# Slot assignment for the last two token groups moved from GpSimd to VectorE, with a double-buffered slot index and a separate semaphore for the final scatter

A Trainium2 kernel in raw Bass, reviewed for correctness before it was run.

## The reference

~~~python
import numpy as np
import jax
import jax.numpy as jnp
def _softmax(x, axis=-1):
    return jax.nn.softmax(x, axis=axis)
def _gelu(x):
    return jax.nn.gelu(x, approximate=True)
def _silu(x):
    return jax.nn.silu(x)
def _sigmoid(x):
    return jax.nn.sigmoid(x)
def _layernorm(x, axis=-1, eps=1e-05):
    m = jnp.mean(x, axis=axis, keepdims=True)
    v = jnp.var(x, axis=axis, keepdims=True)
    return (x - m) / jnp.sqrt(v + eps)
def _scatter_add(tgt, idx, src, axis=0):
    return tgt.at[idx].add(src)
def _segment_sum(src, seg, n):
    return jax.ops.segment_sum(src, seg, n)
kernel_name = 'mk_xattn_ffn_d1_seqx_r4_040e11'
def setup_inputs(seed: int=0):
    np.random.seed(seed)
    _w = jnp.asarray
    def _rec_inputs():
        import jax
        import jax.numpy as jnp
        _rk = jax.random.key(seed)
        x = -0.0002928 + 1 * jax.random.normal(jax.random.fold_in(_rk, 1), (128, 128, 256), jnp.float32)
        _lenS = 128 - jax.random.randint(jax.random.fold_in(_rk, 7), (128,), 0, max(1, 128 // 4) + 1, jnp.int32)
        _lenS2 = 128 - jax.random.randint(jax.random.fold_in(_rk, 8), (128,), 0, max(1, 128 // 4) + 1, jnp.int32)
        _ctx_1024P = jax.random.normal(jax.random.fold_in(_rk, 11), (128, 16, 256), jnp.float32)
        _ctx_1024c = jax.random.dirichlet(jax.random.fold_in(_rk, 511), 0.3 * jnp.ones((16,), jnp.float32), (128, 128))
        _ctx_1024t = jnp.einsum('bsk,bkd->bsd', _ctx_1024c, _ctx_1024P)
        _ctx_1024t = _ctx_1024t * jax.lax.rsqrt(jnp.mean(jnp.square(_ctx_1024t)) + 1e-12) * 0.953939
        ctx_1024 = 4.13588e-05 + 0.999923 * (_ctx_1024t + 0.3 * jax.random.normal(jax.random.fold_in(_rk, 611), (128, 128, 256), jnp.float32))
        return (x, ctx_1024)
    x, ctx_1024 = _rec_inputs()
    def _L0_xattn_setup():
        import jax, jax.numpy as jnp
        import numpy as np
        HIDDEN = 256
        NUM_HEADS = 16
        HEAD_DIM = HIDDEN // NUM_HEADS
        SCALE = 1.0 / float(np.sqrt(HEAD_DIM))
        key = jax.random.key(seed)
        ks = jax.random.split(key, 10)
        B, SQ, SKV = (2, 512, 1024)
        init = 0.02
        return {'query_states': jax.random.normal(ks[0], (B, SQ, HIDDEN), dtype=jnp.float32), 'key_value_states': jax.random.normal(ks[1], (B, SKV, HIDDEN), dtype=jnp.float32), 'Wq': jax.random.normal(ks[2], (HIDDEN, HIDDEN), dtype=jnp.float32) * init, 'bq': jnp.zeros((HIDDEN,), dtype=jnp.float32), 'Wk': jax.random.normal(ks[3], (HIDDEN, HIDDEN), dtype=jnp.float32) * init, 'bk': jnp.zeros((HIDDEN,), dtype=jnp.float32), 'Wv': jax.random.normal(ks[4], (HIDDEN, HIDDEN), dtype=jnp.float32) * init, 'bv': jnp.zeros((HIDDEN,), dtype=jnp.float32), 'Wo': jax.random.normal(ks[5], (HIDDEN, HIDDEN), dtype=jnp.float32) * init, 'bo': jnp.zeros((HIDDEN,), dtype=jnp.float32)}
    _L0_xattn_all = _L0_xattn_setup()
    _L0_xattn_in = {k: v for k, v in _L0_xattn_all.items() if k in ('Wq', 'bq', 'Wk', 'bk', 'Wv', 'bv', 'Wo', 'bo')}
    del _L0_xattn_all
    def _L0_ffn_setup():
        import jax, jax.numpy as jnp
        import numpy as np
        B, K, D = (128, 32, 256)
        E = 32
        H = int(D * 0.25)
        def _rsqrt_uniform(key, shape, d):
            bound = d ** (-0.5)
            return jax.random.uniform(key, shape, jnp.float32, -bound, bound)
        key = jax.random.key(seed)
        ks = jax.random.split(key, 7)
        return {'x': jax.random.normal(ks[0], (B, K, D), jnp.float32), 'router_w': _rsqrt_uniform(ks[1], (E, D), D), 'router_b': _rsqrt_uniform(ks[2], (E,), D), 'weights1': _rsqrt_uniform(ks[3], (E, D, H), H), 'bias1': _rsqrt_uniform(ks[4], (E, H), H), 'weights2': _rsqrt_uniform(ks[5], (E, H, D), D), 'bias2': _rsqrt_uniform(ks[6], (E, D), D)}
    _L0_ffn_all = _L0_ffn_setup()
    _L0_ffn_in = {k: v for k, v in _L0_ffn_all.items() if k in ('router_w', 'router_b', 'weights1', 'bias1', 'weights2', 'bias2')}
    del _L0_ffn_all
    return {'x': x, 'ctx_1024': ctx_1024, 'L0_xattn_Wq': _L0_xattn_in['Wq'], 'L0_xattn_bq': _L0_xattn_in['bq'], 'L0_xattn_Wk': _L0_xattn_in['Wk'], 'L0_xattn_bk': _L0_xattn_in['bk'], 'L0_xattn_Wv': _L0_xattn_in['Wv'], 'L0_xattn_bv': _L0_xattn_in['bv'], 'L0_xattn_Wo': _L0_xattn_in['Wo'], 'L0_xattn_bo': _L0_xattn_in['bo'], 'L0_ffn_router_w': _L0_ffn_in['router_w'], 'L0_ffn_router_b': _L0_ffn_in['router_b'], 'L0_ffn_weights1': _L0_ffn_in['weights1'], 'L0_ffn_bias1': _L0_ffn_in['bias1'], 'L0_ffn_weights2': _L0_ffn_in['weights2'], 'L0_ffn_bias2': _L0_ffn_in['bias2']}
def reference(x, ctx_1024, L0_xattn_Wq, L0_xattn_bq, L0_xattn_Wk, L0_xattn_bk, L0_xattn_Wv, L0_xattn_bv, L0_xattn_Wo, L0_xattn_bo, L0_ffn_router_w, L0_ffn_router_b, L0_ffn_weights1, L0_ffn_bias1, L0_ffn_weights2, L0_ffn_bias2):
    import jax
    import jax.numpy as jnp
    def _L0_xattn_ref(query_states, key_value_states, Wq, bq, Wk, bk, Wv, bv, Wo, bo):
        import jax, jax.numpy as jnp
        import numpy as np
        HIDDEN = 256
        NUM_HEADS = 16
        HEAD_DIM = HIDDEN // NUM_HEADS
        SCALE = 1.0 / float(np.sqrt(HEAD_DIM))
        B, SQ, _ = query_states.shape
        _, SKV, _ = key_value_states.shape
        q = query_states @ Wq.T + bq
        k = key_value_states @ Wk.T + bk
        v = key_value_states @ Wv.T + bv
        q = q.reshape(B, SQ, NUM_HEADS, HEAD_DIM).transpose(0, 2, 1, 3) * SCALE
        k = k.reshape(B, SKV, NUM_HEADS, HEAD_DIM).transpose(0, 2, 1, 3)
        v = v.reshape(B, SKV, NUM_HEADS, HEAD_DIM).transpose(0, 2, 1, 3)
        scores = jnp.einsum('bhqd,bhkd->bhqk', q, k)
        attn = jax.nn.softmax(scores, axis=-1)
        ctx = jnp.einsum('bhqk,bhkd->bhqd', attn, v)
        ctx = ctx.transpose(0, 2, 1, 3).reshape(B, SQ, HIDDEN)
        return ctx @ Wo.T + bo
    def _L0_ffn_ref(x, router_w, router_b, weights1, bias1, weights2, bias2):
        import jax, jax.numpy as jnp
        import numpy as np
        B, K, D = (128, 32, 256)
        E = 32
        H = int(D * 0.25)
        def _rsqrt_uniform(key, shape, d):
            bound = d ** (-0.5)
            return jax.random.uniform(key, shape, jnp.float32, -bound, bound)
        b, k, d = x.shape
        x_flat = x.reshape(-1, d)
        n = x_flat.shape[0]
        logits = x_flat @ router_w.T + router_b
        routed_idx = jnp.argmax(logits, axis=-1)
        def expert_mlp(w1, b1, w2, b2):
            h = jax.nn.relu(x_flat @ w1 + b1)
            return jax.nn.relu(h @ w2 + b2)
        y_all = jax.vmap(expert_mlp)(weights1, bias1, weights2, bias2)
        out_flat = y_all[routed_idx, jnp.arange(n)]
        return out_flat.reshape(b, k, d)
    x = x + _L0_xattn_ref(_layernorm(x, axis=-1), ctx_1024, L0_xattn_Wq, L0_xattn_bq, L0_xattn_Wk, L0_xattn_bk, L0_xattn_Wv, L0_xattn_bv, L0_xattn_Wo, L0_xattn_bo)
    x = x + _L0_ffn_ref(_layernorm(x, axis=-1), L0_ffn_router_w, L0_ffn_router_b, L0_ffn_weights1, L0_ffn_bias1, L0_ffn_weights2, L0_ffn_bias2)
    return x
_drawn_inputs = setup_inputs
def setup_inputs(seed=0):
    import zlib
    import numpy as np
    out = dict(_drawn_inputs(seed))
    spreads = {'L0_xattn_bq': (0.0, 0.8),
     'L0_xattn_bk': (0.0, 0.8),
     'L0_xattn_bv': (0.0, 0.1),
     'L0_xattn_bo': (0.0, 0.1)}
    factors = {'L0_xattn_Wq': 6.776, 'L0_xattn_Wk': 6.384, 'L0_ffn_bias1': 5.772}
    for name, (base, spread) in spreads.items():
        noise = np.random.default_rng([zlib.crc32(name.encode()), seed]).standard_normal(out[name].shape)
        drawn = base * np.exp(spread * noise) if base else spread * noise
        out[name] = jnp.asarray(drawn.astype(out[name].dtype))
    for name, factor in factors.items():
        out[name] = (out[name] * factor).astype(out[name].dtype)
    return out
~~~

## The kernel before

This version passed the check below.

Parts that the change does not touch are left out, as marked.

~~~python
from contextlib import ExitStack
import numpy as np
import concourse.bass as bass
from concourse import mybir
F32 = mybir.dt.float32
F32R = mybir.dt.float32r
BF16 = mybir.dt.bfloat16
I32 = mybir.dt.int32
U32 = mybir.dt.uint32
ALU = mybir.AluOpType
ACT = mybir.ActivationFunctionType
AX = mybir.AxisListType
P = 128
HD = 16
QB = 4
ROW = 260
COL_TOKEN, COL_EXPERT, COL_MEAN, COL_RSTD = 256, 257, 258, 259
NOWHERE = 1 << 30
EPS = 1e-5
RING = 20
GP = 2
W1R = 10
W1C = 192
LAG = 6
DEEP = 4
AT_ONCE = 8
FIRST_PAGES = 40
SCALE = HD ** -0.5
HI_LO = ((0, 0), (0, 1), (1, 0))
ROUND = 1.5 * 2.0 ** 30
C_IDENT, C_TRI, C_MASK, C_SEL, C_DOWN, C_TOKEN, C_ONE = 0, 128, 256, 258, 262, 294, 298
C_ALL = 299
def constants():
    c = np.zeros((P, C_ALL), np.float32)
    p = np.arange(P)
    c[:, C_IDENT:C_IDENT + P] = np.eye(P)
    c[:, C_TRI:C_TRI + P] = p[:, None] < p[None, :]
    c[:, C_MASK:C_MASK + 2] = p[:, None] // HD % 2 == np.arange(2)
    c[:, C_SEL:C_SEL + 4] = -1.0 * (p[:, None] % 32 == np.arange(4))
    c[:, C_DOWN:C_DOWN + 32] = 32 - np.arange(32)
    c[:, C_TOKEN:C_TOKEN + QB] = p[:, None] + P * np.arange(QB)
    c[64, C_ONE] = 1.0
    return c
def build(nc, x, ctxT, wq, wk, wv, wo, bq, bk, bv, bo, wr, rb, w1, w2, consts, out):
    NB = x.shape[0]
    D = x.shape[2]
    NQ = NB // QB
    E = wr.shape[2]
    HID = w2.shape[0] - 1
    TOKENS = NB * P
    PAGES = -(-(TOKENS // P + E) // RING) * RING
    x_q = x.rearrange("(q b) t d -> q t b d", b=QB)
    out_rows = out.rearrange("b t d -> (b t) d")
    pages = nc.dram_tensor("pages", (PAGES * P, ROW), F32).ap()
    page_view = pages.rearrange("(n p) c -> p n c", p=P)
    ctx = ExitStack()
    with ctx:
        def sb(name, shape, dt=F32):
            return ctx.enter_context(nc.sbuf_tensor(name, [P] + shape, dt))
        def ps(name):
            return ctx.enter_context(nc.psum_tensor(name, [P, 512], F32))
        def sem(name):
            return ctx.enter_context(nc.semaphore(name))
# ... lines 64 to 75 left out
        xs = sb("xs", [4, QB, D])
        row = sb("row", [4, QB, ROW])
        xn, xn2 = sb("xn", [QB, D]), sb("xn2", [QB, D])
        xnT = sb("xnT", [2, 2, QB * P], F32R)
# ... lines 80 to 86 left out
        kTh = kT.bitcast(BF16).rearrange("p a c (t w) -> p a c t w", w=2)[:, :, :, :, 1]
        arena = sb("arena", [8192])
        pt = arena[:, 0:4096].rearrange("p (a g i k) -> p a g i k", a=2, g=4, i=4)
        vs = arena[:, 4096:8192].rearrange("p (a u h d) -> p a u h d", a=2, u=QB, h=16)
        wraw = arena[:, 0:6 * D].rearrange("p (w i d) -> p w i d", w=3, i=2)
        mx, mxT = sb("mx", [P], BF16), sb("mxT", [P], BF16)
        tr, inv, nrm, aT = sb("tr", [512]), sb("inv", [16]), sb("nrm", [2 * P]), sb("aT", [2, P])
        st1, ag1, rs1, nm1 = sb("st1", [QB, 6]), sb("ag1", [2, QB, 2]), sb("rs1", [2, QB]), sb("nm1", [2, QB])
        sq2 = sb("sq2", [2])
        lgs, lg = sb("lgs", [P]), sb("lg", [QB, E])
        top, eq, idx = sb("top", [QB]), sb("eq", [QB, E]), sb("idx", [QB])
        hot = sb("hot", [QB, E], BF16)
        rks, fits, slots_old = sb("rks", [(QB + 1) * E]), sb("fits", [QB, E]), sb("slots_old", [QB, E])
        rank, total = rks[:, 0:QB * E].rearrange("p (u e) -> p u e", u=QB), rks[:, QB * E:(QB + 1) * E]
        room, nxt, fresh, need, zer = (sb(n, [E]) for n in ("room", "nxt", "fresh", "need", "zer"))
        run = sb("run", [2, E])
        ends, step_d, grew, shift_d = (sb(n, [E]) for n in ("ends", "step_d", "grew", "shift_d"))
        t1 = sb("t1", [QB, E])
        slot, slot_i = sb("slot", [QB]), sb("slot_i", [QB], U32)
        tok, expert = sb("tok", [QB]), sb("expert", [QB])
        empty = sb("empty", [ROW])
        w2s = sb("w2s", [E, D])
        w1s = qk[:, 0:E * (2 * HID + 1)].rearrange("p (e h) -> p e h", e=E)
        pr = arena[:, 0:RING * ROW].rearrange("p (n c) -> p n c", c=ROW)
        at_pn = RING * ROW
        pn = arena[:, at_pn:at_pn + DEEP * D].rearrange("p (n c) -> p n c", c=D)
        at_pT = at_pn + DEEP * D
        pnT = arena[:, at_pT:at_pT + DEEP * 2 * P].rearrange("p (n t) -> p n t", n=DEEP)
        at_hT = at_pT + DEEP * 2 * P
        hT = arena[:, at_hT:at_hT + DEEP * P].rearrange("p (n t) -> p n t", n=DEEP)
        at_tab = at_hT + DEEP * P
        table = arena[0:1, at_tab:at_tab + PAGES].bitcast(I32)
        w1p = xs[:, :, :, :].rearrange("p q u d -> p (q u d)")[:, 0:W1R * W1C].rearrange("p (n c) -> p n c", c=W1C)
        own_expert = "the program writes 0 or an expert's number, 0 to E - 1, into every row of every page"
        sc = [ps(f"sc{g}") for g in range(4)]
        mb = [ps("m0"), ps("m1")]
        pA, pB = ps("pA"), ps("pB")
        m1h = mb[1][:, :].bitcast(BF16)
        names = """ld_c0 ld_c1 ld_cst ld_wk ld_wq ld_wv ld_b ld_wo ld_wr ld_w1 ld_w2 fill fill0 fill1 fill2 fill3
          pool_init dve_init cst_ready mask_ready wk_hi wq_hi wv_hi wk_lo wq_lo wv_lo w2_zero ex_init
          bvT_done bvT_out bo_done bo_out rbT_done rbp_out rb4_out
          S_done T_done PV_done O_done V_done proj_done mxT_done xnT_done xn2T_done lg_done lgT_done rk_done
          exp_out V_out proj_out xnT_out xn2T_out lgs_out rk_out xn_out xn2_out
          max_out mxT_out tr_out inv_out nrm_out aT_out x2_out sq_out stat1_out agg1_out xnTl_out
          lg_out top_out eq_out pick_out idx_out hot_out scan_out slot_out
          var1_out pow1_out mr1_out rstd1_out mean2_out sq2_out eps2_out var2_out pow2_out rstd2_out
          ctx_hi ctx_out xb_out tok_out expert_out meta_out
          need_out big_out fresh_out ends_out over_out fits_out old_out
          noff_out step_out fresh_slots all_slots grew_out shift_out nxt_old room_out nxt_out own_slots slot_int
          scattered table_in
          w1_out pn_out pT_done h_done y_done pT_out h_out po_out""".split()
        names += [f"ld_x{k}_{u}" for k in range(4) for u in range(QB)]
        names += [f"page_in{g}" for g in range(RING // GP)] + [f"wrote{g}" for g in range(RING // GP)]
        S = {n: sem(n) for n in names}
        def after(eng, name, per, q, k):
            eng.wait_ge(S[name], q * per + k + 1)
        block = ctx.enter_context(nc.Block())
        def live(q):
            return 0 <= q < NQ
        def back(s, u, n):
            d, v = divmod(u - n, QB)
            return s + d, v
        def proj_bank(q, n):
            return (pA, pB, mb[0], mb[1])[n] if q == 0 else pA
        def xnT_bank(q, h):
            return sc[2 + h] if q == 0 else pA
        def chunk_of(s, u):
            return (s + 2, 0) if u == 3 else (s + 1, u + 1)
        @block.sync
        def _(sp):
            def load_x(q, u):
                sp.dma_start(xs[:, q % 4, u], x[q * QB + u]).then_inc(S[f"ld_x{q % 4}_{u}"], 16)
            def load_ctx(q, c):
                if q >= 1:
                    after(sp, "ctx_out", 1, q - 1, 0)
                sp.dma_start(cT[:, c], ctxT[q, :, c]).then_inc(S[f"ld_c{c}"], 16)
            load_ctx(0, 0)
            load_ctx(0, 1)
            sp.dma_start(wraw[:, 1], wk).then_inc(S["ld_wk"], 16)
            for u in range(QB):
                load_x(0, u)
            sp.dma_start(cst[:, :], consts).then_inc(S["ld_cst"], 16)
            sp.dma_start(wraw[:, 2], wv).then_inc(S["ld_wv"], 16)
            sp.dma_start(wraw[:, 0], wq).then_inc(S["ld_wq"], 16)
            for dst, src in ((bq_s[:, :], bq), (bk_s[:, :], bk), (bv_s[:, :], bv), (bo_s[:, :], bo), (rb_s[:, :], rb)):
                sp.dma_start(dst, src).then_inc(S["ld_b"], 16)
            sp.dma_start(wo_s[:, :, :], wo).then_inc(S["ld_wo"], 16)
            for u in range(QB):
                load_x(1, u)
            sp.dma_start(wr_s[:, :, :], wr).then_inc(S["ld_wr"], 16)
            load_ctx(1, 0)
            load_ctx(1, 1)
# ... lines 179 to 182 left out
            for u in range(QB):
                load_x(3, u)
            sp.wait_ge(S["pool_init"], 6)
            sp.dma_start(page_view[:, 0:FIRST_PAGES, :],
                         empty[:, :].unsqueeze(1).to_broadcast([P, FIRST_PAGES, ROW])).then_inc(S["fill"], 16)
            load_ctx(3, 0)
            load_ctx(3, 1)
            for q in range(NQ):
                for u in range(QB):
                    after(sp, "x2_out", 4, q, u)
                    if u == 3 and q >= 2:
                        after(sp, "scattered", 64, q - 2, 63)
                    if live(q + 4):
                        load_x(q + 4, u)
                    n = FIRST_PAGES + 4 * q + u
                    if n < PAGES:
                        sp.dma_start(page_view[:, n, :], empty[:, :]).then_inc(S[f"fill{q % 4}"], 16)
                    if u == 3 and live(q + 4):
                        load_ctx(q + 4, 0)
                    if u == 0 and q >= 1 and live(q + 3):
                        load_ctx(q + 3, 1)
                if q == 1:
                    sp.dma_start(w2s[64:P, :, :], empty[64:P, 0:D].unsqueeze(1).to_broadcast([64, E, D])).then_inc(S["w2_zero"], 16)
                if q == 5:
                    sp.wait_ge(S["w2_zero"], 16)
                    sp.dma_start(w2s[0:HID + 1, :, :], w2).then_inc(S["ld_w2"], 16)
            after(sp, "T_done", 16, NQ - 1, 15)
            sp.dma_start(w1s, w1).then_inc(S["ld_w1"], 16)
            sp.wait_ge(S["scattered"], 64 * NQ)
            with nc.allow_non_contiguous_dma(reason="one word of each page"):
                sp.dma_start(table, pages.rearrange("(n p) c -> n p c", p=P)[:, 0, COL_EXPERT:COL_EXPERT + 1]
                             .rearrange("n c -> c n").bitcast(I32)).then_inc(S["table_in"], 16)
            for n in range(0, PAGES, GP):
                g = n % RING // GP
                if n >= RING:
                    sp.wait_ge(S[f"wrote{g}"], n // RING * (16 * GP))
                for k in range(GP):
                    sp.dma_start(pr[:, g * GP + k, :], page_view[:, n + k, :]).then_inc(S[f"page_in{g}"], 16)
            for g in range(RING // GP):
                sp.wait_ge(S[f"wrote{g}"], 16 * GP * (PAGES // RING))
        @block.gpsimd
        def _(pool):
            pool.memset(half[:, :], -0.5).then_inc(S["pool_init"], 1)
            pool.memset(mx[:, :], 0.0).then_inc(S["pool_init"], 1)
            for a in range(2):
                ins = pool.memset(vs[:, a, :, :, HD:2 * HD], 1.0)
            ins.then_inc(S["pool_init"], 1)
            pool.memset(empty[:, :], 0.0).then_inc(S["pool_init"], 1)
            pool.memset(room[:, :], 0.0)
            pool.memset(nxt[:, :], 0.0).then_inc(S["pool_init"], 1)
            pool.wait_ge(S["pool_init"], 5)
            pool.memset(empty[:, COL_TOKEN:COL_TOKEN + 1].bitcast(I32), NOWHERE).then_inc(S["pool_init"], 1)
            pool.wait_ge(S["pool_init"], 6)
            last_slot, last_token = pool.to_reg(PAGES * P - 1), pool.to_reg(TOKENS - 1)
            def rstd1(q):
                r, m, g = rs1[:, q % 2, :], nm1[:, q % 2, :], ag1[:, q % 2]
                after(pool, "agg1_out", 4, q, 3)
                if q >= 2:
                    after(pool, "xn_out", 2, q - 2, 1)
                pool.tensor_scalar(r, g[:, :, 1], EPS, None, ALU.add).then_inc(S["var1_out"], 1)
                after(pool, "var1_out", 1, q, 0)
                pool.tensor_tensor(r, r, half[:, :], ALU.pow).then_inc(S["pow1_out"], 1)
                after(pool, "pow1_out", 1, q, 0)
                pool.tensor_tensor(m, g[:, :, 0], r, ALU.mult).then_inc(S["mr1_out"], 1)
                after(pool, "mr1_out", 1, q, 0)
                pool.tensor_scalar(m, m, -1.0, None, ALU.mult).then_inc(S["rstd1_out"], 1)
            def rstd2(q, h):
                r, m = row[:, q % 4, 2 * h:2 * h + 2, COL_RSTD], row[:, q % 4, 2 * h:2 * h + 2, COL_MEAN]
                after(pool, "sq_out", 4, q, 2 * h + 1)
                pool.tensor_scalar(m, m, -1.0 / D, None, ALU.mult).then_inc(S["mean2_out"], 1)
                pool.tensor_scalar(r, r, EPS, None, ALU.add).then_inc(S["eps2_out"], 1)
                after(pool, "mean2_out", 2, q, h)
                pool.tensor_tensor(sq2[:, :], m, m, ALU.mult).then_inc(S["sq2_out"], 1)
                after(pool, "sq2_out", 2, q, h)
                after(pool, "eps2_out", 2, q, h)
                pool.tensor_tensor(r, r, sq2[:, :], ALU.subtract).then_inc(S["var2_out"], 1)
                after(pool, "var2_out", 2, q, h)
                pool.tensor_tensor(r, r, half[:, 0:2], ALU.pow).then_inc(S["pow2_out"], 1)
                after(pool, "pow2_out", 2, q, h)
                pool.tensor_tensor(m, m, r, ALU.mult).then_inc(S["rstd2_out"], 1)
            def add_bo(q):
                if q == 0:
                    pool.wait_ge(S["bo_out"], 1)
                after(pool, "xn_out", 2, q, 1)
                pool.tensor_tensor(xs[:, q % 4], xs[:, q % 4], bo_s[:, :].unsqueeze(1).to_broadcast([P, QB, D]),
                                   ALU.add).then_inc(S["xb_out"], 1)
            def split(q):
                for c in range(2):
# ... lines 271 to 274 left out
                after(pool, "ctx_hi", 1, q, 0)
                pool.tensor_tensor(cLo[:, q % 2], cT[:, :, :], cHi[:, q % 2].bitcast(F32), ALU.subtract).then_inc(S["ctx_out"], 1)
            def meta(q):
                if q == 0:
                    pool.wait_ge(S["ld_cst"], 16)
                    pool.tensor_copy(tok[:, :], cst[:, C_TOKEN:C_TOKEN + QB]).then_inc(S["tok_out"], 1)
                after(pool, "idx_out", 1, q, 0)
                pool.tensor_scalar(expert[:, :], idx[:, :], -1.0, float(E), ALU.mult, ALU.add).then_inc(S["expert_out"], 1)
                after(pool, "tok_out", 1, q, 0)
                pool.tensor_copy(row[:, q % 4, :, COL_TOKEN].bitcast(I32), tok[:, :])
                after(pool, "expert_out", 1, q, 0)
                pool.tensor_copy(row[:, q % 4, :, COL_EXPERT].bitcast(I32), expert[:, :]).then_inc(S["meta_out"], 1)
                pool.tensor_scalar(tok[:, :], tok[:, :], float(QB * P), None, ALU.add).then_inc(S["tok_out"], 1)
            def each(t):
                return t[:, :].unsqueeze(1).to_broadcast([P, QB, E])
            def fresh_pages(q):
                after(pool, "rk_out", 1, q, 0)
                pool.tensor_tensor(need[:, :], total, room[:, :], ALU.subtract).then_inc(S["need_out"], 1)
                after(pool, "need_out", 1, q, 0)
                pool.tensor_scalar(fresh[:, :], need[:, :], (P - 1.0) / 2, ROUND, ALU.add, ALU.add).then_inc(S["big_out"], 1)
                after(pool, "big_out", 1, q, 0)
                pool.tensor_scalar(fresh[:, :], fresh[:, :], ROUND, None, ALU.subtract).then_inc(S["fresh_out"], 1)
                pool.tensor_tensor(fits[:, :, :], rank, each(room), ALU.subtract).then_inc(S["over_out"], 1)
                after(pool, "fresh_out", 1, q, 0)
                pool.tensor_tensor(ends[:, :], fresh[:, :], room[:, :], ALU.add).then_inc(S["ends_out"], 1)
                after(pool, "over_out", 1, q, 0)
                pool.tensor_scalar(fits[:, :, :], fits[:, :, :], 0.0, None, ALU.is_ge).then_inc(S["fits_out"], 1)
                pool.tensor_tensor(slots_old[:, :, :], rank, each(nxt), ALU.add).then_inc(S["old_out"], 1)
            def place(q):
                after(pool, "scan_out", 1, q, 0)
                after(pool, "ends_out", 1, q, 0)
                pool.tensor_tensor(step_d[:, :], run[:, q % 2, :], ends[:, :], ALU.subtract).then_inc(S["noff_out"], 1)
                pool.tensor_scalar(grew[:, :], fresh[:, :], 1.0, None, ALU.min).then_inc(S["grew_out"], 1)
                after(pool, "noff_out", 1, q, 0)
                pool.tensor_tensor(step_d[:, :], step_d[:, :], nxt[:, :], ALU.subtract).then_inc(S["step_out"], 1)
                pool.tensor_tensor(room[:, :], ends[:, :], total, ALU.subtract).then_inc(S["room_out"], 1)
                after(pool, "step_out", 1, q, 0)
                after(pool, "fits_out", 1, q, 0)
                pool.tensor_tensor(t1[:, :, :], fits[:, :, :], each(step_d), ALU.mult).then_inc(S["fresh_slots"], 1)
                pool.tensor_tensor(nxt[:, :], nxt[:, :], total, ALU.add).then_inc(S["nxt_old"], 1)
                after(pool, "fresh_slots", 1, q, 0)
                after(pool, "old_out", 1, q, 0)
                pool.tensor_tensor(t1[:, :, :], t1[:, :, :], slots_old[:, :, :], ALU.add).then_inc(S["all_slots"], 1)
                after(pool, "grew_out", 1, q, 0)
                pool.tensor_tensor(shift_d[:, :], grew[:, :], step_d[:, :], ALU.mult).then_inc(S["shift_out"], 1)
                after(pool, "all_slots", 1, q, 0)
                pool.tensor_tensor(t1[:, :, :], t1[:, :, :], hot[:, :, :], ALU.mult).then_inc(S["own_slots"], 1)
                after(pool, "shift_out", 1, q, 0)
                after(pool, "nxt_old", 1, q, 0)
                pool.tensor_tensor(nxt[:, :], nxt[:, :], shift_d[:, :], ALU.add).then_inc(S["nxt_out"], 1)
            def slots_as_integers(q):
                if q >= 1:
                    pool.wait_ge(S["scattered"], q * 64)
                after(pool, "slot_out", 1, q, 0)
                pool.tensor_copy(slot_i[:, :], slot[:, :]).then_inc(S["slot_int"], 1)
            def scatter(q):
                if q == 0:
                    pool.wait_ge(S["fill"], 16)
                if FIRST_PAGES + 4 * q < PAGES:
                    pool.wait_ge(S[f"fill{q % 4}"], q // 4 * 64 + 64)
                after(pool, "slot_int", 1, q, 0)
                after(pool, "meta_out", 1, q, 0)
                for u in range(QB):
                    pool.indirect_dma_start(
                        pages, bass.IndirectOffsetOnAxis(slot_i[:, u:u + 1], 0), row[:, q % 4, u, :], None,
                        bounds_check=last_slot, oob_is_err=False).then_inc(S["scattered"], 16)
            split(0)
            rstd1(0)
            split(1)
            for s in range(-1, NQ + 3):
                if live(s - 1):
                    rstd2(s - 1, 0)
                if live(s - 3):
                    place(s - 3)
                if live(s + 2):
                    rstd1(s + 2)
                if s >= 0 and live(s + 2):
                    split(s + 2)
                if live(s - 3):
                    slots_as_integers(s - 3)
                if live(s + 1):
                    add_bo(s + 1)
                if live(s - 3):
                    if live(s - 1):
                        after(pool, "sq_out", 4, s - 1, 3)
                    scatter(s - 3)
                if live(s - 1):
                    rstd2(s - 1, 1)
                if live(s - 2):
                    meta(s - 2)
                    fresh_pages(s - 2)
            for n in range(PAGES):
                r = n % RING
                after(pool, "po_out", 1, n, 0)
                pool.indirect_dma_start(
                    out_rows, bass.IndirectOffsetOnAxis(pr[:, r, COL_TOKEN:COL_TOKEN + 1].bitcast(U32), 0),
                    pr[:, r, 0:D], None, bounds_check=last_token, oob_is_err=False).then_inc(S[f"wrote{r // GP}"], 16)
        @block.scalar
        def _(act):
            act.wait_ge(S["ld_wk"], 16)
            act.activation(wqkv[:, 1, 0], wraw[:, 1], ACT.Copy).then_inc(S["wk_hi"], 1)
            act.wait_ge(S["ld_wv"], 16)
            act.activation(wqkv[:, 2, 0], wraw[:, 2], ACT.Copy).then_inc(S["wv_hi"], 1)
            act.wait_ge(S["ld_wq"], 16)
            act.activation(wqkv[:, 0, 0], wraw[:, 0], ACT.Copy, scale=SCALE).then_inc(S["wq_hi"], 1)
            def norm1(q, u):
                after(act, "rstd1_out", 1, q, 0)
                ins = act.activation(xn[:, u, :], xs[:, q % 4, u, :], ACT.Identity,
                                     scale=rs1[:, q % 2, u:u + 1], bias=nm1[:, q % 2, u:u + 1])
                if u % 2:
                    ins.then_inc(S["xn_out"], 1)
            def norm2(q, u):
                after(act, "rstd2_out", 2, q, u // 2)
                if u == 0:
                    after(act, "sq_out", 4, q, 2)
                ins = act.activation(xn2[:, u, :], row[:, q % 4, u, 0:D], ACT.Identity,
                                     scale=row[:, q % 4, u, COL_RSTD:COL_RSTD + 1],
                                     bias=row[:, q % 4, u, COL_MEAN:COL_MEAN + 1])
                if u % 2:
                    ins.then_inc(S["xn2_out"], 1)
            def squares(q, u):
                after(act, "x2_out", 4, q, u)
                act.activation(xn2[:, 2 * (u // 3), :], row[:, q % 4, u, 0:D], ACT.Square, scale=D ** -0.5,
                               accum_out=row[:, q % 4, u, COL_RSTD:COL_RSTD + 1]).then_inc(S["sq_out"], 1)
            def xnT_copy(q, h):
                after(act, "xnT_done", 2, q, h)
# ... lines 401 to 414 left out
            def proj_copy(q, n):
                after(act, "proj_done", 4, q, n)
                c = n % 2
                if n < 2:
                    ins = act.activation(kT[:, q % 2, c], proj_bank(q, n)[:, :], ACT.Identity, bias=bk_s[:, c:c + 1])
                else:
                    for m in range(2):
                        ins = act.activation(qM[:, q % 2, m, c], proj_bank(q, n)[:, :], ACT.Identity,
# ... lines 423 to 432 left out
            def rank_copy(q):
                after(act, "rk_done", 1, q, 0)
                if q >= 1:
                    after(act, "own_slots", 1, q - 1, 0)
                act.activation(rks[:, :], sc[1][:, 0:(QB + 1) * E], ACT.Copy).then_inc(S["rk_out"], 1)
            act.wait_ge(S["ld_b"], 80)
            for s in range(-2, NQ + 2):
                for u in range(QB):
                    if u < 2 and live(s + 1):
# ... lines 442 to 496 left out
        def _(dve):
            dve.memset(run[:, :, :], 0.0).then_inc(S["dve_init"], 1)
            dve.memset(zer[:, :], 0.0).then_inc(S["dve_init"], 1)
            dve.memset(ones_b[:, :], 1.0).then_inc(S["dve_init"], 1)
# ... lines 501 to 521 left out
            def residual(q, u):
                after(dve, "O_done", 4, q, u)
                if u == 0:
                    after(dve, "xb_out", 1, q, 0)
                    if q >= 4:
                        after(dve, "scattered", 64, q - 4, 63)
                dve.scalar_tensor_tensor(row[:, q % 4, u, 0:D], pB[:, 0:D], 1.0, xs[:, q % 4, u, :], ALU.mult, ALU.add,
                                         accum_out=row[:, q % 4, u, COL_MEAN:COL_MEAN + 1]).then_inc(S["x2_out"], 1)
            def mxT_copy(q, u):
                after(dve, "mxT_done", 4, q, u)
                dve.tensor_copy(mxT[:, :], m1h[:, 0:P]).then_inc(S["mxT_out"], 1)
            def xnT_lo(q, h):
                after(dve, "xnT_out", 2, q, h)
                hi, lo = (xnT[:, n, :, 2 * P * h:2 * P * (h + 1)] for n in range(2))
                dve.tensor_tensor(lo, xnT_bank(q, h)[:, :].rearrange("p (c t) -> p c t", c=2), hi.bitcast(F32),
                                  ALU.subtract).then_inc(S["xnTl_out"], 1)
            def normalise(q, u):
                after(dve, "PV_done", 4, q, u)
# ... lines 540 to 543 left out
                dve.tensor_tensor(nrm[:, :].rearrange("p (k m d) -> p m k d", m=2, d=HD),
                                  tr[:, :].rearrange("p (m k r) -> p m k r", m=2, r=32)[:, :, :, 0:HD],
                                  inv[:, :].rearrange("p (m k) -> p m k", m=2).unsqueeze(3).to_broadcast([P, 2, 8, HD]),
                                  ALU.mult).then_inc(S["nrm_out"], 1)
                after(dve, "nrm_out", 4, q, u)
                dve.transpose(aT[:, :, :].rearrange("p c t -> p (c t)"), nrm[:, :]).then_inc(S["aT_out"], 1)
            def over_e(t):
                return t[:, :].unsqueeze(2).to_broadcast([P, QB, E])
            def best(q):
                after(dve, "lg_out", 1, q, 0)
                own("top_out", q + 1, dve.tensor_reduce(top[:, :], lg[:, :, :], AX.X, ALU.max))
                dve.tensor_tensor(eq[:, :, :], lg[:, :, :], over_e(top), ALU.is_equal).then_inc(S["eq_out"], 1)
            def choose(q):
                down = cst[:, C_DOWN:C_DOWN + E].unsqueeze(1).to_broadcast([P, QB, E])
                after(dve, "eq_out", 1, q, 0)
                own("pick_out", q + 1, dve.tensor_tensor(eq[:, :, :], eq[:, :, :], down, ALU.mult))
                if q >= 1:
                    after(dve, "expert_out", 1, q - 1, 0)
                own("idx_out", q + 1, dve.tensor_reduce(idx[:, :], eq[:, :, :], AX.X, ALU.max))
                if q >= 1:
                    after(dve, "own_slots", 1, q - 1, 0)
                dve.tensor_tensor(hot[:, :, :], down, over_e(idx), ALU.is_equal).then_inc(S["hot_out"], 1)
            def scan(q):
                after(dve, "fresh_out", 1, q, 0)
                dve.tensor_tensor_scan(run[:, q % 2, :], fresh[:, :], zer[:, :], run[:, 1 - q % 2, E - 1:E],
                                       ALU.add, ALU.add).then_inc(S["scan_out"], 1)
            def slot_sum(q):
                after(dve, "own_slots", 1, q, 0)
                if q >= 1:
                    after(dve, "slot_int", 1, q - 1, 0)
                dve.tensor_reduce(slot[:, :], t1[:, :, :], AX.X, ALU.add).then_inc(S["slot_out"], 1)
            def low(w):
                dve.wait_ge(S[("wq_hi", "wk_hi", "wv_hi")[w]], 1)
                dve.scalar_tensor_tensor(wqkv[:, w, 1], wraw[:, w], SCALE if w == 0 else 1.0, wqkv[:, w, 0].bitcast(F32),
                                         ALU.mult, ALU.subtract).then_inc(S[("wq_lo", "wk_lo", "wv_lo")[w]], 1)
            def query_masks():
                dve.wait_ge(S["ld_b"], 16 * 5)
                for m in range(2):
                    ins = dve.tensor_scalar(bqm[:, m, :], bq_s[:, :], cst[:, C_MASK + m:C_MASK + m + 1], SCALE, ALU.mult, ALU.mult)
                ins.then_inc(S["mask_ready"], 1)
                dve.tensor_copy(rb4[:, :, :], rb_s[:, :].unsqueeze(1).to_broadcast([P, QB, E])).then_inc(S["rb4_out"], 1)
            def biases():
                dve.wait_ge(S["bvT_done"], 1)
                dve.tensor_copy(bvT[:, :, :].rearrange("p c t -> p (c t)"), pB[:, 0:2 * P]).then_inc(S["bvT_out"], 1)
                dve.wait_ge(S["rbT_done"], 1)
                dve.tensor_copy(rbp[:, :], sc[3][:, 0:1]).then_inc(S["rbp_out"], 1)
            def output_bias():
                dve.wait_ge(S["bo_done"], 1)
                dve.tensor_tensor(bo_s[:, :], bo_s[:, :], pB[:, 0:D], ALU.add).then_inc(S["bo_out"], 1)
            stats1(0, (0, 1, 2, 3))
            dve.wait_ge(S["ld_cst"], 16)
            dve.tensor_copy(ident_b[:, :], cst[:, C_IDENT:C_IDENT + P])
            dve.tensor_copy(tri_b[:, :], cst[:, C_TRI:C_TRI + P])
            dve.tensor_copy(sel_b[:, :, :], cst[:, C_SEL:C_SEL + 4].unsqueeze(2).to_broadcast([P, 4, P])).then_inc(S["cst_ready"], 1)
            low(1)
            low(2)
            low(0)
            query_masks()
            for s in range(-2, NQ + 3):
                for u in range(QB):
# ... lines 604 to 609 left out
                        residual(q2, u2)
                    if live(s):
                        mxT_copy(s, u)
                    if u < 2 and live(s + 1):
                        xnT_lo(s + 1, u)
                    if u == 2 and live(s - 2):
                        choose(s - 2)
                    if s == 0 and u == 0:
                        output_bias()
                    if live(q1):
                        normalise(q1, u1)
                    if live(qn):
                        maxima(qn, un, 0)
                    if s == -1 and u == 3:
                        biases()
                    if u == 0:
                        if live(s + 3):
                            stats1(s + 3, (0,))
                        if live(s - 3):
                            slot_sum(s - 3)
                    if u == 1 and live(s - 2):
                        best(s - 2)
                    if u == 2 and live(s + 3):
                        stats1(s + 3, (1, 2))
                    if u == 3:
                        if live(s + 3):
                            stats1(s + 3, (3,))
                        if live(s - 2):
                            scan(s - 2)
            def page_norm(n, e):
                r = n % RING
                if n >= W1R:
                    after(dve, "h_out", 1, n - W1R, 0)
                dve.tensor_copy(w1p[:, n % W1R, 0:2 * HID + 1], w1s[:, bass.ds(e, 1), :].rearrange("p e h -> p (e h)")).then_inc(S["w1_out"], 1)
                if r % GP == 0:
                    dve.wait_ge(S[f"page_in{r // GP}"], (n // RING + 1) * (16 * GP))
                if n >= DEEP:
                    after(dve, "pT_done", 1, n - DEEP, 0)
                dve.tensor_scalar(pn[:, n % DEEP, :], pr[:, r, 0:D], pr[:, r, COL_RSTD:COL_RSTD + 1],
                                  pr[:, r, COL_MEAN:COL_MEAN + 1], ALU.mult, ALU.add).then_inc(S["pn_out"], 1)
            def page_out(n):
                r = n % RING
                after(dve, "y_done", 1, n, 0)
                dve.scalar_tensor_tensor(pr[:, r, 0:D], mid[n % 4][:, 0:D], 0.0, pr[:, r, 0:D], ALU.max, ALU.add).then_inc(S["po_out"], 1)
            mid = [mb[0], mb[1], pA, pB]
            dve.memset(w1p[:, :, 2 * HID + 1:W1C], 0.0)
            dve.tensor_copy(hT[64:P, :, :].rearrange("p n t -> p (n t)"),
                            cst[64:P, C_ONE:C_ONE + 1].to_broadcast([64, DEEP * P])).then_inc(S["ex_init"], 1)
            dve.wait_ge(S["ld_w1"], 16)
            dve.wait_ge(S["table_in"], 16)
            for n in range(PAGES + LAG):
                if n < PAGES:
# ... lines 662 to 667 left out
        def _(pe):
            ident = cst[:, C_IDENT:C_IDENT + P]
            def transposes(q, h, src, name):
                bank = xnT_bank(q, h) if name == "xnT_done" else pA
                for c in range(2):
                    for v in range(2):
                        ins = pe.transpose(bank[:, (2 * c + v) * P:(2 * c + v + 1) * P], src[:, 2 * h + v, c * P:(c + 1) * P], ident)
                ins.then_inc(S[name], 1)
            def project(q, n):
                c = n % 2
                w = 1 if n < 2 else 0
                for i in range(2):
                    for a, b in HI_LO:
                        src = (cHi, cLo)[b][:, q % 2] if n < 2 else xnT[:, b]
                        ins = pe.matmul(proj_bank(q, n)[:, :], wqkv[:, w, a, i, c * P:(c + 1) * P], src[:, i, :],
                                        start=(i == 0 and (a, b) == HI_LO[0]), stop=(i == 1 and (a, b) == HI_LO[-1]))
# ... lines 684 to 701 left out
            def scores(q, u):
                for c in range(2):
                    for g in range(4):
                        rows = slice(32 * g, 32 * g + 32)
                        dst = sc[g][:, :].rearrange("p (m c t) -> p c m t", m=2, c=2)[:, c]
                        pe.matmul(dst, kT[rows, q % 2, c, u * P:(u + 1) * P], qM[rows, q % 2, :, c, u * P:(u + 1) * P],
                                  start=(c == 0), stop=False, skip_group_check=True)
            def subtract_max(q, u):
                after(pe, "mxT_out", 4, q, u)
# ... lines 711 to 882 left out
            pe.wait_ge(S["ld_w2"], 16)
            pe.wait_ge(S["table_in"], 16)
            for n in range(PAGES + 4):
                if n < PAGES:
# ... lines 887 to 893 left out
def kernel(**inputs):
# ... lines 895 to 922 left out
    args = [nc.dram_tensor(k, v.shape, mybir.dt.from_np(v.dtype), kind="ExternalInput").ap() for k, v in arrays.items()]
    args.append(nc.dram_tensor("out", x.shape, F32, kind="ExternalOutput").ap())
# ... lines 925 to 928 left out
~~~

## The change

The page-slot arithmetic after the final attention groups forms a serial tail on GpSimd. For the last two groups, the change runs that arithmetic on VectorE in `last_places`, as one chain ending in `slot_sum`. `slot_i` gets two halves, and the last scatter counts on `scattered_last`, so it can be issued while the previous scatter is still in flight. In the trip `s == NQ`, the second half of `rstd2` also moves ahead of the scatter so that the last normalisation starts earlier.

~~~diff
--- before.py
+++ after.py
@@ -101,9 +101,9 @@
         room, nxt, fresh, need, zer = (sb(n, [E]) for n in ("room", "nxt", "fresh", "need", "zer"))
         run = sb("run", [2, E])
         ends, step_d, grew, shift_d = (sb(n, [E]) for n in ("ends", "step_d", "grew", "shift_d"))
         t1 = sb("t1", [QB, E])
-        slot, slot_i = sb("slot", [QB]), sb("slot_i", [QB], U32)
+        slot, slot_i = sb("slot", [QB]), sb("slot_i", [2, QB], U32)
         tok, expert = sb("tok", [QB]), sb("expert", [QB])
         empty = sb("empty", [ROW])
         w2s = sb("w2s", [E, D])
         w1s = qk[:, 0:E * (2 * HID + 1)].rearrange("p (e h) -> p e h", e=E)
@@ -132,9 +132,9 @@
           var1_out pow1_out mr1_out rstd1_out mean2_out sq2_out eps2_out var2_out pow2_out rstd2_out
           ctx_hi ctx_out xb_out tok_out expert_out meta_out
           need_out big_out fresh_out ends_out over_out fits_out old_out
           noff_out step_out fresh_slots all_slots grew_out shift_out nxt_old room_out nxt_out own_slots slot_int
-          scattered table_in
+          scattered scattered_last table_in
           w1_out pn_out pT_done h_done y_done pT_out h_out po_out""".split()
         names += [f"ld_x{k}_{u}" for k in range(4) for u in range(QB)]
         names += [f"page_in{g}" for g in range(RING // GP)] + [f"wrote{g}" for g in range(RING // GP)]
         S = {n: sem(n) for n in names}
@@ -207,9 +207,10 @@
                     sp.wait_ge(S["w2_zero"], 16)
                     sp.dma_start(w2s[0:HID + 1, :, :], w2).then_inc(S["ld_w2"], 16)
             after(sp, "T_done", 16, NQ - 1, 15)
             sp.dma_start(w1s, w1).then_inc(S["ld_w1"], 16)
-            sp.wait_ge(S["scattered"], 64 * NQ)
+            sp.wait_ge(S["scattered"], 64 * (NQ - 1))
+            sp.wait_ge(S["scattered_last"], 64)
             with nc.allow_non_contiguous_dma(reason="one word of each page"):
                 sp.dma_start(table, pages.rearrange("(n p) c -> n p c", p=P)[:, 0, COL_EXPERT:COL_EXPERT + 1]
                              .rearrange("n c -> c n").bitcast(I32)).then_inc(S["table_in"], 16)
             for n in range(0, PAGES, GP):
@@ -322,12 +323,12 @@
                 after(pool, "shift_out", 1, q, 0)
                 after(pool, "nxt_old", 1, q, 0)
                 pool.tensor_tensor(nxt[:, :], nxt[:, :], shift_d[:, :], ALU.add).then_inc(S["nxt_out"], 1)
             def slots_as_integers(q):
-                if q >= 1:
+                if 1 <= q < NQ - 1:
                     pool.wait_ge(S["scattered"], q * 64)
                 after(pool, "slot_out", 1, q, 0)
-                pool.tensor_copy(slot_i[:, :], slot[:, :]).then_inc(S["slot_int"], 1)
+                pool.tensor_copy(slot_i[:, q % 2, :], slot[:, :]).then_inc(S["slot_int"], 1)
             def scatter(q):
                 if q == 0:
                     pool.wait_ge(S["fill"], 16)
                 if FIRST_PAGES + 4 * q < PAGES:
@@ -335,17 +336,17 @@
                 after(pool, "slot_int", 1, q, 0)
                 after(pool, "meta_out", 1, q, 0)
                 for u in range(QB):
                     pool.indirect_dma_start(
-                        pages, bass.IndirectOffsetOnAxis(slot_i[:, u:u + 1], 0), row[:, q % 4, u, :], None,
-                        bounds_check=last_slot, oob_is_err=False).then_inc(S["scattered"], 16)
+                        pages, bass.IndirectOffsetOnAxis(slot_i[:, q % 2, u:u + 1], 0), row[:, q % 4, u, :], None,
+                        bounds_check=last_slot, oob_is_err=False).then_inc(S["scattered" if q < NQ - 1 else "scattered_last"], 16)
             split(0)
             rstd1(0)
             split(1)
             for s in range(-1, NQ + 3):
                 if live(s - 1):
                     rstd2(s - 1, 0)
-                if live(s - 3):
+                if live(s - 3) and s - 3 < NQ - 2:
                     place(s - 3)
                 if live(s + 2):
                     rstd1(s + 2)
                 if s >= 0 and live(s + 2):
@@ -354,16 +355,19 @@
                     slots_as_integers(s - 3)
                 if live(s + 1):
                     add_bo(s + 1)
                 if live(s - 3):
-                    if live(s - 1):
+                    if s == NQ:
+                        rstd2(s - 1, 1)
+                    elif live(s - 1):
                         after(pool, "sq_out", 4, s - 1, 3)
                     scatter(s - 3)
-                if live(s - 1):
+                if live(s - 1) and s < NQ:
                     rstd2(s - 1, 1)
                 if live(s - 2):
                     meta(s - 2)
-                    fresh_pages(s - 2)
+                    if s - 2 < NQ - 2:
+                        fresh_pages(s - 2)
             for n in range(PAGES):
                 r = n % RING
                 after(pool, "po_out", 1, n, 0)
                 pool.indirect_dma_start(
@@ -566,8 +570,48 @@
             def scan(q):
                 after(dve, "fresh_out", 1, q, 0)
                 dve.tensor_tensor_scan(run[:, q % 2, :], fresh[:, :], zer[:, :], run[:, 1 - q % 2, E - 1:E],
                                        ALU.add, ALU.add).then_inc(S["scan_out"], 1)
+            def each(t):
+                return t[:, :].unsqueeze(1).to_broadcast([P, QB, E])
+            def last_places(q):
+                after(dve, "rk_out", 1, q, 0)
+                after(dve, "room_out", 1, q - 1, 0)
+                after(dve, "nxt_out", 1, q - 1, 0)
+                dve.tensor_tensor(need[:, :], total, room[:, :], ALU.subtract).then_inc(S["need_out"], 1)
+                dve.tensor_tensor(fits[:, :, :], rank, each(room), ALU.subtract).then_inc(S["over_out"], 1)
+                after(dve, "need_out", 1, q, 0)
+                dve.tensor_scalar(fresh[:, :], need[:, :], (P - 1.0) / 2, ROUND, ALU.add, ALU.add).then_inc(S["big_out"], 1)
+                dve.tensor_tensor(slots_old[:, :, :], rank, each(nxt), ALU.add).then_inc(S["old_out"], 1)
+                after(dve, "big_out", 1, q, 0)
+                dve.tensor_scalar(fresh[:, :], fresh[:, :], ROUND, None, ALU.subtract).then_inc(S["fresh_out"], 1)
+                after(dve, "over_out", 1, q, 0)
+                dve.tensor_scalar(fits[:, :, :], fits[:, :, :], 0.0, None, ALU.is_ge).then_inc(S["fits_out"], 1)
+                scan(q)
+                dve.tensor_tensor(ends[:, :], fresh[:, :], room[:, :], ALU.add).then_inc(S["ends_out"], 1)
+                after(dve, "scan_out", 1, q, 0)
+                after(dve, "ends_out", 1, q, 0)
+                dve.tensor_tensor(step_d[:, :], run[:, q % 2, :], ends[:, :], ALU.subtract).then_inc(S["noff_out"], 1)
+                after(dve, "noff_out", 1, q, 0)
+                dve.tensor_tensor(step_d[:, :], step_d[:, :], nxt[:, :], ALU.subtract).then_inc(S["step_out"], 1)
+                dve.tensor_scalar(grew[:, :], fresh[:, :], 1.0, None, ALU.min).then_inc(S["grew_out"], 1)
+                after(dve, "step_out", 1, q, 0)
+                after(dve, "fits_out", 1, q, 0)
+                dve.tensor_tensor(t1[:, :, :], fits[:, :, :], each(step_d), ALU.mult).then_inc(S["fresh_slots"], 1)
+                after(dve, "fresh_slots", 1, q, 0)
+                after(dve, "old_out", 1, q, 0)
+                dve.tensor_tensor(t1[:, :, :], t1[:, :, :], slots_old[:, :, :], ALU.add).then_inc(S["all_slots"], 1)
+                after(dve, "all_slots", 1, q, 0)
+                dve.tensor_tensor(t1[:, :, :], t1[:, :, :], hot[:, :, :], ALU.mult).then_inc(S["own_slots"], 1)
+                slot_sum(q)
+                if q < NQ - 1:
+                    dve.tensor_tensor(room[:, :], ends[:, :], total, ALU.subtract).then_inc(S["room_out"], 1)
+                    dve.tensor_tensor(nxt[:, :], nxt[:, :], total, ALU.add).then_inc(S["nxt_old"], 1)
+                    after(dve, "grew_out", 1, q, 0)
+                    dve.tensor_tensor(shift_d[:, :], grew[:, :], step_d[:, :], ALU.mult).then_inc(S["shift_out"], 1)
+                    after(dve, "shift_out", 1, q, 0)
+                    after(dve, "nxt_old", 1, q, 0)
+                    dve.tensor_tensor(nxt[:, :], nxt[:, :], shift_d[:, :], ALU.add).then_inc(S["nxt_out"], 1)
             def slot_sum(q):
                 after(dve, "own_slots", 1, q, 0)
                 if q >= 1:
                     after(dve, "slot_int", 1, q - 1, 0)
@@ -624,19 +668,21 @@
                         biases()
                     if u == 0:
                         if live(s + 3):
                             stats1(s + 3, (0,))
-                        if live(s - 3):
+                        if live(s - 3) and s - 3 < NQ - 2:
                             slot_sum(s - 3)
                     if u == 1 and live(s - 2):
                         best(s - 2)
                     if u == 2 and live(s + 3):
                         stats1(s + 3, (1, 2))
                     if u == 3:
                         if live(s + 3):
                             stats1(s + 3, (3,))
-                        if live(s - 2):
+                        if live(s - 2) and s - 2 < NQ - 2:
                             scan(s - 2)
+                        elif live(s - 2):
+                            last_places(s - 2)
             def page_norm(n, e):
                 r = n % RING
                 if n >= W1R:
                     after(dve, "h_out", 1, n - W1R, 0)
~~~

## The check

The check is the build for the chip, then a run in the instruction-level simulator with its race detector on. The run must end, and the outputs must be finite and agree with the reference within bounds. The ways it can end:

A. it passes
B. a data race: two accesses to the same memory (SBUF, PSUM or DRAM) that nothing orders, a PSUM bank conflict among them
C. a semaphore race: a wait that different increments can meet, or an increment or clear that is not ordered with a wait and can change what the wait sees
D. deadlock or hang: instructions wait on each other for ever, whether the build finds the cycle, the simulator stops, or the run times out
E. NaN or inf turns up in an output or on the way
F. wrong values: finite, but they differ from the reference by more than the check allows
G. a read of memory that was never written or still holds another tile's data, or an access out of bounds
H. the build refuses the kernel: no space, an operand or instruction that the hardware rules do not allow, or a check of the builder such as low-precision accumulation
I. the chip stops the program with an error

## The review, before the run

Sizes: NB = 128, so NQ = 32. PAGES = 160. GpSimd keeps groups 0 to 29 and VectorE takes 30 and 31.

**Semaphores that change producer.** `need_out` through `nxt_out` get 30 increments from GpSimd, then VectorE's.
- `last_places(30)` first waits `room_out` ≥ 30 and `nxt_out` ≥ 30. The `nxt_out` instruction is the last of `place(29)`, so every GpSimd increment precedes VectorE's first.
- `own_slots` of group 29 is also awaited by `slot_sum(29)` at s = 32, u = 0.
- VectorE's waits for 31 and 32 can therefore be met only by its own increments.
- ScalarE's `rank_copy(31)` waits `own_slots` ≥ 31. VectorE's 32nd increment follows `rk_out(31)`, so that wait is unambiguous.
- `room_out`, `nxt_old`, `shift_out`, `grew_out` and `nxt_out` have no shown waiter for group 31 beyond what is issued.

**`rks` (least trusted place).** In `last_places(30)`, `room = ends - total` and `nxt = nxt + total` come after the `own_slots` increment. In `place` they came before it. `rank_copy(31)` overwrites `rks` after `own_slots(30)` and `rk_done(31)`, so `own_slots` alone no longer protects `total`.
- `rk_done(31)` needs PE to read `hot` of group 31, which `choose(31)` writes at s = 33, u = 2. That is later in VectorE order than all of `last_places(30)` at s = 32, u = 3.
- A later increment covering earlier work on one engine is already relied on, for example the three copies under `cst_ready`.
- The reads are therefore ordered before the overwrite.

**VectorE depending on itself.** The Trainium skill's VectorE page says its drain does not make a same-engine read-after-write safe.
- Each such link has a wait: `need_out`, `big_out`, `over_out`, `fresh_out` (inside `scan`), `scan_out`, `ends_out`, `noff_out`, `step_out`, `fits_out`, `fresh_slots`, `old_out`, `all_slots`, `own_slots`, `grew_out`, `shift_out` and `nxt_old`.
- `hot` is covered through `rk_out`. `room` and `nxt` for group 31 are covered by the waits at entry.
- `t1` is rewritten for group 31 after `slot_sum(30)`. The `own` waits in `choose(31)` and then `rk_out(31)` lie between.

**`run`.** Group 30 writes half 0 and seeds from half 1. Group 31 does the reverse. GpSimd's last read of half 1, in `place(29)`, precedes `nxt_out(29)`.

**`slot` and `slot_i`.** `slot_sum(31)` waits `slot_int(30)`. `slots_as_integers(31)` drops its DMA wait and writes half 1, last read by scatter 29. Group 30 already waited `scattered` ≥ 1920, which only scatters 0 to 29 can supply. Scatter 30 still reads half 0.

**Scatter counts.** `scattered` ends at 31 × 64 = 1984 and `scattered_last` at 64. SP waits for exactly those before `table`. The separate semaphore avoids the mixed count that the DMA page warns of when in-flight DMAs share one. Other `scattered` waits reach at most 1920.

**`pages`.** Scatters 30 and 31 may overlap in time, but their slots are disjoint. Four scatters of one group already ran unordered. All fills are awaited by group 29, since 40 + 4·29 + 3 = 159.

**Deadlock.** At s = 32 VectorE waits `rk_out(30)`, `room_out(29)`, `nxt_out(29)` and `slot_int(29)`. The old `scan(30)` waited at the same point on `fresh_out(30)`, which GpSimd produced after all of these. For group 31, `rk_out(31)` and `slot_int(30)` were likewise implied by `fresh_out(31)`. `rstd2(31, 1)` moves ahead of scatter 29, but its outside wait, `sq_out` of (31, 3), already stood there. It still runs exactly once.

**Call coverage.** `place`, `fresh_pages`, `slot_sum` and `scan` run separately for 0 to 29, and `last_places` for 30 and 31. None is skipped or doubled.

**Reuse after the loop.** VectorE's writes to `hT` and `w1p` follow its own waits on `PV_done(31)` and `xb_out`.

**Numerics.** The fp32 operations are the same. ROUND = 1.5·2^30 has spacing 128, and need + 63.5 never ties. Slots stay under 20480, so they are exact.

**Build.** Shapes and broadcasts match forms VectorE already uses. There are 156 named semaphores. `slot_i` grows by 16 bytes per partition.

Chances: A 88%, B 5%, C 2%, D 2%, E 0.3%, F 1.2%, G 0.5%, H 0.8%, I 0.2%.

Forecast: A

## The result

The version passed the check.

## An earlier try

An earlier version of this change failed with a semaphore race:

~~~text
SemaphoreRace: Pool (I-3534) increments semaphore 209:scattered from 1728 to 1744 and is not ordered after SP (I-580)'s wait for it >= 1728, which can be met by Pool (I-3457) (incremented it to 1680), Pool (I-3458) (incremented it to 1696), Pool (I-3459) (incremented it to 1712), Pool (I-3460) (incremented it to 1728) and also by Pool (I-3458) (incremented it to 1696), Pool (I-3459) (incremented it to 1712), Pool (I-3460) (incremented it to 1728) and this update: on hardware the wait may pass after either.
~~~

From that version to this one:

~~~diff
--- before.py
+++ after.py
@@ -127,19 +127,19 @@
           bvT_done bvT_out bo_done bo_out rbT_done rbp_out rb4_out
           S_done T_done PV_done O_done V_done proj_done mxT_done xnT_done xn2T_done lg_done lgT_done rk_done
           exp_out V_out proj_out xnT_out xn2T_out lgs_out rk_out xn_out xn2_out
           max_out mxT_out tr_out inv_out nrm_out aT_out x2_out sq_out stat1_out agg1_out xnTl_out
           lg_out top_out eq_out pick_out idx_out hot_out scan_out slot_out
           var1_out pow1_out mr1_out rstd1_out mean2_out sq2_out eps2_out var2_out pow2_out rstd2_out
           ctx_hi ctx_out xb_out tok_out expert_out meta_out
           need_out big_out fresh_out ends_out over_out fits_out old_out
           noff_out step_out fresh_slots all_slots grew_out shift_out nxt_old room_out nxt_out own_slots slot_int
-          scattered table_in
+          scattered scattered_last table_in
           w1_out pn_out pT_done h_done y_done pT_out h_out po_out""".split()
         names += [f"ld_x{k}_{u}" for k in range(4) for u in range(QB)]
         names += [f"page_in{g}" for g in range(RING // GP)] + [f"wrote{g}" for g in range(RING // GP)]
         S = {n: sem(n) for n in names}
         def after(eng, name, per, q, k):
             eng.wait_ge(S[name], q * per + k + 1)
         block = ctx.enter_context(nc.Block())
         def live(q):
             return 0 <= q < NQ
@@ -202,19 +202,20 @@
                     if u == 0 and q >= 1 and live(q + 3):
                         load_ctx(q + 3, 1)
                 if q == 1:
                     sp.dma_start(w2s[64:P, :, :], empty[64:P, 0:D].unsqueeze(1).to_broadcast([64, E, D])).then_inc(S["w2_zero"], 16)
                 if q == 5:
                     sp.wait_ge(S["w2_zero"], 16)
                     sp.dma_start(w2s[0:HID + 1, :, :], w2).then_inc(S["ld_w2"], 16)
             after(sp, "T_done", 16, NQ - 1, 15)
             sp.dma_start(w1s, w1).then_inc(S["ld_w1"], 16)
-            sp.wait_ge(S["scattered"], 64 * NQ)
+            sp.wait_ge(S["scattered"], 64 * (NQ - 1))
+            sp.wait_ge(S["scattered_last"], 64)
             with nc.allow_non_contiguous_dma(reason="one word of each page"):
                 sp.dma_start(table, pages.rearrange("(n p) c -> n p c", p=P)[:, 0, COL_EXPERT:COL_EXPERT + 1]
                              .rearrange("n c -> c n").bitcast(I32)).then_inc(S["table_in"], 16)
             for n in range(0, PAGES, GP):
                 g = n % RING // GP
                 if n >= RING:
                     sp.wait_ge(S[f"wrote{g}"], n // RING * (16 * GP))
                 for k in range(GP):
                     sp.dma_start(pr[:, g * GP + k, :], page_view[:, n + k, :]).then_inc(S[f"page_in{g}"], 16)
@@ -317,33 +318,33 @@
                 pool.tensor_tensor(t1[:, :, :], t1[:, :, :], slots_old[:, :, :], ALU.add).then_inc(S["all_slots"], 1)
                 after(pool, "grew_out", 1, q, 0)
                 pool.tensor_tensor(shift_d[:, :], grew[:, :], step_d[:, :], ALU.mult).then_inc(S["shift_out"], 1)
                 after(pool, "all_slots", 1, q, 0)
                 pool.tensor_tensor(t1[:, :, :], t1[:, :, :], hot[:, :, :], ALU.mult).then_inc(S["own_slots"], 1)
                 after(pool, "shift_out", 1, q, 0)
                 after(pool, "nxt_old", 1, q, 0)
                 pool.tensor_tensor(nxt[:, :], nxt[:, :], shift_d[:, :], ALU.add).then_inc(S["nxt_out"], 1)
             def slots_as_integers(q):
-                if q >= 2:
-                    pool.wait_ge(S["scattered"], (q - 1) * 64)
+                if 1 <= q < NQ - 1:
+                    pool.wait_ge(S["scattered"], q * 64)
                 after(pool, "slot_out", 1, q, 0)
                 pool.tensor_copy(slot_i[:, q % 2, :], slot[:, :]).then_inc(S["slot_int"], 1)
             def scatter(q):
                 if q == 0:
                     pool.wait_ge(S["fill"], 16)
                 if FIRST_PAGES + 4 * q < PAGES:
                     pool.wait_ge(S[f"fill{q % 4}"], q // 4 * 64 + 64)
                 after(pool, "slot_int", 1, q, 0)
                 after(pool, "meta_out", 1, q, 0)
                 for u in range(QB):
                     pool.indirect_dma_start(
                         pages, bass.IndirectOffsetOnAxis(slot_i[:, q % 2, u:u + 1], 0), row[:, q % 4, u, :], None,
-                        bounds_check=last_slot, oob_is_err=False).then_inc(S["scattered"], 16)
+                        bounds_check=last_slot, oob_is_err=False).then_inc(S["scattered" if q < NQ - 1 else "scattered_last"], 16)
             split(0)
             rstd1(0)
             split(1)
             for s in range(-1, NQ + 3):
                 if live(s - 1):
                     rstd2(s - 1, 0)
                 if live(s - 3) and s - 3 < NQ - 2:
                     place(s - 3)
                 if live(s + 2):
~~~

## Which parts matter

Each of these was run through the same check:

- the change without its part at lines 326 to 340 (from `if q >= 1:`) of the kernel before: was refused by the build ("AssertionError: tensor_copy free size mismatch: AP[0] has 8 elements per partition, AP[1] has 4 elements per partition /   line 971, in kernel: build(nc, *args) /   line 224, in build: @block.gpsimd")

## Why

**The `scattered` count.** The earlier try decides this place.

- There `slots_as_integers(q)` waited only for `(q - 1) * 64`. Scatter 27 could therefore be issued once 26 · 64 = 1664 had arrived, with scatter 26 still in flight.
- SP's wait for 1728 = 27 · 64 is the one meant to show that scatters 0 to 26 have landed. It comes from `after(sp, "scattered", 64, q - 2, 63)` at q = 28.
- The detector reported that scatter 26's four DMAs could meet it, and that three of them plus the first of scatter 27 could meet it too. The Trainium skill's DMA page describes the same mixing when DMAs in flight share a semaphore.

The passing version closes this in two lines:

- `if 1 <= q < NQ - 1:` with `pool.wait_ge(S["scattered"], q * 64)` runs for q = 1 to 30. No DMA of scatter q is issued until exactly 64q has arrived, so a wait for 64q can be met only by scatters 0 to q − 1.
- For q = 31 the wait is skipped, so scatter 31 may overlap scatter 30. It counts on `scattered_last`. `scattered` stops at 31 · 64 = 1984 and `scattered_last` at 64, which are the two values SP awaits before it reads `table`.

With one semaphore and that last wait skipped, SP's final wait for `64 * NQ` would still need every increment, and no other printed wait asks for more than 1920. Whether the separate semaphore is needed was not run.

**`slot_i`.** Scatter 30 reads half 0. `slots_as_integers(31)` writes half 1, last read by scatter 29, and Pool already waited for 1920 before converting group 30. The run without lines 326 to 340 was refused because a `[2, QB]` destination met a four-element source. It shows only that the declaration and the indexing belong together. It does not test the overlap.

**Change of producer.** `last_places(30)` waits `room_out` ≥ 30 and `nxt_out` ≥ 30. The second is on the last instruction of `place(29)`, so all of Pool's increments on the shared names precede VectorE's.

**VectorE reading its own results.** Each dependent pair in `last_places` has a wait between, for example `after(dve, "noff_out", 1, q, 0)`. The skill's VectorE page says the drain between operations does not make such a read safe.

**`rks`.** In group 30, `room` and `nxt` read `total` after the `own_slots` increment, which is what `rank_copy(31)` waits for. The overwrite also waits for `rk_done(31)`. By its role that count needs `hot` of group 31, which `choose(31)` writes later in VectorE's order. The PE lines are left out, and no run isolates this link.

**Deadlock.** In Pool's trip s = 32, after `rstd2(31, 0)`, the code order is `place(29)`, `slots_as_integers(29)`, `rstd2(31, 1)`, `scatter(29)`. VectorE's `last_places(30)`, at s = 32 and u = 3, waits for `nxt_out(29)` and `slot_int(29)`. Both precede `rstd2(31, 1)` on Pool. The wait on `sq_out` stood before `scatter(29)` already.

**Numbers.** `need + 63.5` is exact, and adding ROUND, whose spacing is 128, rounds it to whole pages. A need of 0 gives 63.5 and no page; a need of 1 gives 64.5 and one page.

The evidence does not settle whether every wait is needed, nor why the earlier try was reported at 1728 rather than at a smaller count.

## On a chip

The pass does not show that the ROUND step rounds on VectorE silicon as it does in the simulator; nothing shown covers that. It also leaves open whether reads of `total` issued after `own_slots` always finish before ScalarE rewrites `rks`. The read for `nxt` is behind the wait on `nxt_old` in `last_places(30)`; the read for `room` rests on VectorE completing its work in order.

## The review in hindsight

The forecast was right. The deciding step was the pair of paragraphs on `slot_i` and the scatter counts: 1920 "which only scatters 0 to 29 can supply", `scattered` ending at 1984, and a separate semaphore for the one scatter that may overlap another. That is where the earlier try failed.

There is one small gap. For the remaining waits the review says only "Other `scattered` waits reach at most 1920". A maximum does not show that the values in between are unambiguous, and the earlier try failed at one of those, 1728. The line that closes them is `if 1 <= q < NQ - 1:` with its wait for `q * 64`, which keeps two scatters from being in flight on `scattered` in any trip.

The place called least trusted, `rks`, did hold, and the argument given for it agrees with the pass.

## What to carry to other kernels

When a buffer is doubled so that a second DMA can be issued before the first has landed, look again at every wait on their shared semaphore, not only the final one. A count of 64q proves that the first q transfers landed only if the next one cannot yet have incremented it. Check what rules that out for each such wait, for example a full wait before each issue or a semaphore of its own for the overlapping transfer, and recompute the totals awaited at the end.
